# A change to a kernel

A Trainium2 kernel in raw Bass. Each change is traced through the code before it is run; then its result is given, and at the end why.

## The inputs

From the reference program:

~~~python
kernel_name = 'mk_vit_tower_d1_tok_img768_r4_7ef2d5'
~~~

The reference program's inputs, by name, type and shape:

~~~text
x: float32 [64, 224, 224, 3]
L0_tok_W: float32 [768, 192]
L0_tok_b: float32 [192]
L0_attn_W_A: float32 [192, 12]
L0_attn_W_V: float32 [192, 192]
L0_attn_W_proj: float32 [192, 192]
L0_attn_b_proj: float32 [192]
L0_ffn_slot_params: float32 [192, 8, 4]
L0_ffn_scale: float32 []
L0_ffn_W_down: float32 [8, 192, 24]
L0_ffn_b_down: float32 [8, 24]
L0_ffn_W_up: float32 [8, 24, 192]
L0_ffn_b_up: float32 [8, 192]
~~~

## The kernel

This version passes the check below. Parts that the changes do not touch are left out, as marked.

~~~python
import numpy as np
from contextlib import ExitStack
import concourse.bass as bass
from concourse import mybir
from concourse.alu_op_type import AluOpType as ALU
F32 = mybir.dt.float32
ACT = mybir.ActivationFunctionType
AX = mybir.AxisListType
IMAGES, SIDE, PATCH, COLORS = 64, 224, 16, 3
GRID = SIDE // PATCH
TOK = GRID * GRID
HALF = TOK // 2
QTR = HALF // 2
DIM = 192
CH = DIM // 2
PIX = PATCH * COLORS
PDIM = PATCH * PIX
KQ = PDIM // 128
HEADS = 12
HD = DIM // HEADS
GI = 8
GROUPS = IMAGES // GI
GROWS = GI * GRID
QI = 4
NE, NP = 8, 4
SLOTS = NE * NP
HID = DIM // 8
LN_EPS, L2_EPS = 1e-5, 1e-6
VECTOR_LINKS = 33
def tables():
    j = np.arange(HALF)[:, None]
    k_even, k_odd = 2 * np.arange(QTR), 2 * np.arange(QTR) + 1
    def cos_sin(tokens, cos_k, sin_k):
        w = 2 * np.pi / TOK
        return np.cos(w * tokens * cos_k), np.sin(w * tokens * sin_k)
    k = np.concatenate([k_even, k_odd])
    even_c, even_s = cos_sin(j, k_even[None], k_even[None])
    even_s[:, 0] = (-1.0) ** j[:, 0]
    odd_c, odd_s = cos_sin(j, k_odd[None], k_odd[None])
    forward = np.stack([np.concatenate([even_c, even_s], 1), np.concatenate([odd_c, odd_s], 1)], 1)
    t = np.arange(TOK)
    inv_c, inv_s = cos_sin(t[None], k[:, None], k[:, None])
    weight = np.where(k == 0, 1.0, 2.0)[:, None] / TOK
    inv_c, inv_s = inv_c * weight, inv_s * weight
    inv_s[0] = (-1.0) ** t / TOK
    inverse = np.stack([inv_c, inv_s], 1)
    all_c, all_s = cos_sin(t[:, None], k[None], k[None])
    own_s = all_c.copy()
    own_s[:, 0] = (-1.0) ** t
    heads = np.stack([all_c, own_s, -all_s], 1) / TOK
    heads = heads.reshape(2, HALF, 3, HALF).transpose(1, 0, 2, 3)
    mask = np.zeros((128, 2, NE, NP))
    one = np.zeros((128, 1))
    for n in range(NE):
        mask[32 * (n % 4):32 * (n % 4) + HID + 1, n // 4, n, :] = 1.0
        one[32 * (n % 4) + HID] = 1.0
    out = {"ident": np.eye(128), "forward": forward, "inverse": inverse, "heads": heads,
           "mask": mask.reshape(128, 2, SLOTS), "one": one}
    return {n: np.ascontiguousarray(a, dtype=np.float32) for n, a in out.items()}
def build(nc, x, tok_W, tok_b, W_A, W_V, W_proj, b_proj, slot_params, scale, W_down, b_down, W_up,
          b_up, t_ident, t_forward, t_inverse, t_heads, t_mask, t_one, out):
    ctx = ExitStack()
    with ctx:
        def sb(name, shape):
            return ctx.enter_context(nc.sbuf_tensor(name, shape, F32))
        def sem(name):
            return ctx.enter_context(nc.semaphore(name))
# ... lines 68 to 73 left out
        w_tok = sb("w_tok", [128, KQ, DIM])
        b_tok = sb("b_tok", [GROWS, DIM])
        w_a = sb("w_a", [CH, 2, 32])
        w_v = sb("w_v", [CH, 2, DIM])
# ... lines 78 to 87 left out
        b_dn = sb("b_dn", [128, 2])
        x_raw = [sb(f"x_raw{i}", [GROWS, PATCH, GRID // 2 * PIX]) for i in range(2)]
        x_pat = [sb(f"x_pat{i}", [GROWS, PDIM]) for i in range(2)]
        x_t = [sb(f"x_t{i}", [128, KQ, GROWS]) for i in range(2)]
        h_rows = sb("h_rows", [GROWS, GRID, DIM])
        h = sb("h", [HALF, 2, GI, DIM])
        h1 = sb("h1", [HALF, 2, GI, DIM])
# ... lines 95 to 104 left out
        z_t = [sb(f"z_t{i}", [HALF, 2, 128]) for i in range(2)]
        coef = [sb(f"coef{i}", [HALF, 4, QI, HEADS]) for i in range(2)]
        v_own = [sb(f"v_own{i}", [HALF, 2, DIM]) for i in range(2)]
        v_cross = [sb(f"v_cross{i}", [HALF, 2, DIM]) for i in range(2)]
# ... lines 109 to 115 left out
        d_t = [sb(f"d_t{i}", [HALF, 2, 128]) for i in range(2)]
        c_s = [sb(f"c_s{i}", [HALF, 2 * QI, SLOTS]) for i in range(2)]
        c_e = [sb(f"c_e{i}", [HALF, 2 * QI, SLOTS]) for i in range(2)]
        c_n = [sb(f"c_n{i}", [HALF, 2 * QI, SLOTS]) for i in range(2)]
        c_m = sb("c_m", [HALF, 2, 3, 2 * QI])
        c_t = [sb(f"c_t{i}", [128, 2, HALF]) for i in range(2)]
        xs = [sb(f"xs{i}", [128, DIM]) for i in range(2)]
        xs_t = sb("xs_t", [CH, 2, GI, NE, NP])
        hid = sb("hid", [128, 2, GI * NP])
        hid1 = sb("hid1", [128, 2, GI * NP])
        hid_blk = sb("hid_blk", [128, 2, GI, NE, NP])
        y_blk = [sb(f"y_blk{i}", [128, QI, DIM]) for i in range(2)]
        o_sb = [sb(f"o_sb{i}", [HALF, 2, QI, DIM]) for i in range(2)]
        bank = [ctx.enter_context(nc.psum_tensor(f"bank{i}", [128, 512], F32)) for i in range(8)]
        TR, HB, P = bank[0:2], bank[2:4], bank[4:8]
        s_embed = sem("s_embed")
        s_const = sem("s_const")
        s_zero = sem("s_zero")
        s_pool = sem("s_pool")
        s_ready = sem("s_ready")
        s_x = [sem(f"s_x{i}") for i in range(2)]
        s_pat = sem("s_pat")
        s_tr = sem("s_tr")
        s_xt = sem("s_xt")
        s_tok = sem("s_tok")
        s_rows = sem("s_rows")
        s_h = sem("s_h")
        s_var = sem("s_var")
        s_rstd = sem("s_rstd")
        s_xln = sem("s_xln")
        s_sd = sem("s_sd")
        s_A = sem("s_A")
        s_spec = sem("s_spec")
        s_zp = sem("s_zp")
        s_za = sem("s_za")
        s_zv = sem("s_zv")
        s_B = sem("s_B")
        s_v = sem("s_v")
        s_u = sem("s_u")
        s_E = sem("s_E")
        s_mix = sem("s_mix")
        s_D = sem("s_D")
# ... lines 158 to 186 left out
        s_vl = sem("s_vl")
        x_v = x.rearrange("b (i r) (s w) c -> s (b i) r (w c)", r=PATCH, s=2)
        out_v = out.rearrange("(q b) (c p) d -> q p c b d", b=QI, p=HALF)
        first = [
            (ident[:, :], t_ident), (w_tok[:, :, :], tok_W.rearrange("(q p) e -> p q e", p=128)),
            (b_tok[:, :], tok_b.rearrange("(o e) -> o e", o=1).to_broadcast([GROWS, DIM])),
        ]
        consts = [
# ... lines 195 to 202 left out
        padded = [(w_a[:, :, 0:HEADS], W_A.rearrange("(s p) e -> p s e", p=CH))]
        for s in range(2):
            padded.append((w_dn[:, s, :, 0:HID], W_down[:, s * CH:(s + 1) * CH, :].rearrange("n p m -> p n m")))
        for n in range(NE):
            at = 32 * (n % 4)
            padded.append((w_up[at:at + HID, n // 4, :], W_up[n]))
            padded.append((w_up[at + HID:at + HID + 1, n // 4, :], b_up[n:n + 1, :]))
            padded.append((b_dn[at:at + HID, n // 4:n // 4 + 1], b_down[n:n + 1, :].rearrange("o m -> m o")))
        N_CONST = 16 * (len(consts) + len(padded))
        block = ctx.enter_context(nc.Block())
        @block.sync
        def _(sp):
            def held(*values):
                return [v if isinstance(v, int) else sp.snap(v) for v in values]
            def load_x(g):
                first_row, out0, out1 = held(g * GROWS, g * GRID - 7, g * GRID)
                for s in range(2):
                    if not isinstance(g, int) or g > 0:
                        sp.wait_ge(s_pat, (out0, out1)[s])
                    sp.dma_start(x_raw[s][:, :, :], x_v[s, bass.ds(first_row, GROWS)]).then_inc(s_x[s], 16)
            def move_h(g):
                sp.wait_ge(s_rows, g * GRID + GRID)
                for b in range(GI):
                    for c in range(2):
                        r0 = b * GRID + c * (GRID // 2)
                        sp.dma_start(h[:, c, b, :], h_rows[r0:r0 + GRID // 2, :, :]).then_inc(s_h, 16)
            def store(g):
                quad0, quad1, out0, out1 = held(g * 2, g * 2 + 1, g * 8 + 4, g * 8 + 8)
                for q in range(2):
                    sp.wait_ge(s_o, (out0, out1)[q])
                    for c in range(2):
                        sp.dma_start(out_v[bass.ds((quad0, quad1)[q], 1), :, c].rearrange("o p b d -> (o p) b d"),
                                     o_sb[q][:, c, :, :]).then_inc(s_out, 16)
            for dst, src in first[:1]:
                sp.dma_start(dst, src).then_inc(s_embed, 16)
            sp.dma_start(x_raw[0][:, :, :], x_v[0, 0:GROWS]).then_inc(s_x[0], 16)
            for dst, src in first[1:]:
                sp.dma_start(dst, src).then_inc(s_embed, 16)
            sp.dma_start(x_raw[1][:, :, :], x_v[1, 0:GROWS]).then_inc(s_x[1], 16)
            for dst, src in consts:
                sp.dma_start(dst, src).then_inc(s_const, 16)
            sp.wait_ge(s_zero, 1)
            for dst, src in padded:
                sp.dma_start(dst, src).then_inc(s_const, 16)
            sp.sem_inc(s_out, 16)
            load_x(1)
            move_h(0)
            with sp.Fori(0, GROUPS - 2) as g:
                load_x(g + 2)
                move_h(g + 1)
# ... lines 253 to 255 left out
            store(GROUPS - 1)
            sp.wait_ge(s_out, 16 + GROUPS * 64)
        @block.gpsimd
        def _(pool):
# ... lines 260 to 269 left out
            def group(g):
                for q in range(2):
                    b4 = slice(q * QI, q * QI + QI)
                    pool.wait_ge(s_var, g * 2 + q + 1)
                    nc.gpsimd.tensor_tensor(sm[:, 1, :, b4], sm[:, 3, :, b4], neg_halves[0:HALF, :, b4],
                                            ALU.pow).then_inc(s_rstd, 1)
                    for b in range(q * QI, q * QI + QI):
                        pool.wait_ge(s_xln, g * GI + b + 1)
                        if b >= 4:
                            pool.wait_ge(s_A, g * GI + b - 3)
                        a = xln[b % 4]
                        nc.gpsimd.tensor_tensor(sumdif[b % 4][:, 0, :], a[:, 0, :], a[:, 1, :], ALU.add)
                        nc.gpsimd.tensor_tensor(sumdif[b % 4][:, 1, :], a[:, 0, :], a[:, 1, :],
                                                ALU.subtract).then_inc(s_sd, 1)
                def roots(q):
                    b4 = slice(q * QI, q * QI + QI)
                    pool.wait_ge(s_var2, g * 2 + q + 1)
                    nc.gpsimd.tensor_tensor(sm[:, 5, :, b4], sm[:, 2, :, b4], halves[0:HALF, :, b4], ALU.pow)
                    nc.gpsimd.tensor_tensor(sm[:, 6, :, b4], sm[:, 3, :, b4], halves[0:HALF, :, b4],
                                            ALU.pow).then_inc(s_root, 1)
                for b in range(GI):
                    pool.wait_ge(s_v, g * GI + b + 1)
                    if b >= 2:
                        pool.wait_ge(s_E, g * GI + b - 1)
                    u, a, c = u_spec[b % 2], v_own[b % 2], v_cross[b % 2]
                    nc.gpsimd.tensor_tensor(u[:, 0, :], a[:, 0, :], c[:, 1, :], ALU.add)
                    nc.gpsimd.tensor_tensor(u[:, 1, :], a[:, 1, :], c[:, 0, :], ALU.add).then_inc(s_u, 1)
                    if b == 6:
                        roots(0)
                roots(1)
            with pool.Fori(0, GROUPS - 1) as g:
                group(g)
            group(GROUPS - 1)
        @block.scalar
        def _(act):
            def x_evac(g, j):
                n = g * GRID + j
                for i in range(2):
                    if i == 0 and (j >= 2 or not isinstance(g, int) or g > 0):
                        act.wait_ge(s_tok, n - 1)
                    act.wait_ge(s_tr, 2 * n + i + 1)
                    nc.scalar.copy(x_t[j % 2][:, 3 * i:3 * i + 3, :],
                                   TR[i][:, 0:3 * GROWS].rearrange("p (q m) -> p q m", q=3)).then_inc(s_xt, 1)
            def spectra(g, b):
                act.wait_ge(s_A, g * GI + b + 1)
                nc.scalar.copy(spec[b][:, :, :],
                               P[b % 2][0:CH, 0:2 * TOK].rearrange("p (s k) -> p s k", s=2)).then_inc(s_spec, 1)
            def two_halves(bk, parts, n):
                return bk[0:parts, 0:2 * n].rearrange("p (c k) -> p c k", c=2)
            def head_step(g, q, step):
                pa, pb = (P[2], P[3]) if q == 0 else (P[0], P[1])
                act.wait_ge(s_zp, g * 10 + head_order("p", q, step) + 1)
                if step == 0:
                    nc.scalar.copy(zh[q][:, :], pa[:, 0:TOK]).then_inc(s_za, 1)
                elif step == 1:
                    nc.scalar.copy(zh_t[q][:, :, :], two_halves(pb, HALF, 128)).then_inc(s_za, 1)
                elif step == 2:
                    act.wait_ge(s_zv, g * 4 + head_order("v", q, 0) + 1)
                    nc.scalar.activation(z_e[q][:, :], pa[:, 0:TOK], ACT.Exp, bias=z_m[:, q, 0:1],
                                         accum_out=z_m[:, q, 1:2]).then_inc(s_za, 1)
                elif step == 3:
                    nc.scalar.copy(z_t[q][:, :, :], two_halves(pb, HALF, 128)).then_inc(s_za, 1)
                else:
                    c = pa[0:HALF, 0:3 * QI * HEADS].rearrange("p (k b h) -> p k b h", k=3, b=QI)
                    nc.scalar.copy(coef[q][:, 0:3, :, :], c)
                    nc.scalar.mul(coef[q][:, 3, :, :], c[:, 2], -1.0).then_inc(s_za, 1)
            def mixed(g, b):
                act.wait_ge(s_E, g * GI + b + 1)
                if b >= 2:
                    act.wait_ge(s_D, g * GI + b - 1)
                nc.scalar.copy(mix_t[b % 2][0:CH, :, :], two_halves(P[2], CH, TOK)).then_inc(s_mix, 1)
            def xn_evac(g, b):
                act.wait_ge(s_X, g * GI + b + 1)
                nc.scalar.copy(xn_t[b % 2][:, :, :], two_halves(P[b % 2], CH, TOK)).then_inc(s_xnt, 1)
            def logits(g, q):
                act.wait_ge(s_L, g * 2 + q + 1)
                nc.scalar.copy(lg[q][:, :], P[2 + q][:, 0:TOK]).then_inc(s_la, 1)
                act.wait_ge(s_lmax, g * 2 + q + 1)
                nc.scalar.activation(d_e[q][:, :], P[2 + q][:, 0:TOK], ACT.Exp, bias=d_m[:, q, 0:1],
                                     accum_out=d_m[:, q, 1:2]).then_inc(s_la, 1)
            def dispatch_evac(g, q):
                act.wait_ge(s_DT, g * 2 + q + 1)
                nc.scalar.copy(d_t[q][:, :, :], two_halves(P[1 + 2 * q], HALF, 128)).then_inc(s_dt, 1)
            def combine_exp(g, q):
                act.wait_ge(s_csub, g * 2 + q + 1)
                nc.scalar.activation(c_e[q][:, :, :], c_s[q][:, :, :], ACT.Exp).then_inc(s_cexp, 1)
            def combine_evac(g, q):
                act.wait_ge(s_CT, g * 2 + q + 1)
                nc.scalar.copy(c_t[q][:, :, :], two_halves(P[q], 128, HALF)).then_inc(s_ct, 1)
            def slots_evac(g, q):
                act.wait_ge(s_XST, g * 2 + q + 1)
                nc.scalar.copy(xs_t[:, :, q * QI:q * QI + QI].rearrange("p s b n m -> p s (b n m)"),
                               two_halves(P[2 + q], CH, 128)).then_inc(s_xst, 1)
            def gelu(g):
                act.wait_ge(s_DN, g + 1)
                for i in range(2):
                    last = nc.scalar.activation(hid[:, i, :], P[2][:, i * 32:i * 32 + 32], ACT.Gelu,
                                                bias=b_dn[:, i:i + 1])
                last.then_inc(s_gelu, 1)
            def y_evac(g, q):
                act.wait_ge(s_UP, g * 2 + q + 1)
                for b in range(QI):
                    at = slice(32 * b, 32 * b + 32)
                    last = nc.scalar.copy(y_blk[q][at, b, :], P[3 - q][at, 0:DIM])
                last.then_inc(s_yb, 1)
            def group(g, tok):
                def embed(j):
                    if tok:
                        x_evac(g + 1, j)
                for j in range(4):
                    embed(j)
                for b in range(4):
                    spectra(g, b)
                embed(4)
                head_step(g, 0, 0)
                spectra(g, 4)
                spectra(g, 5)
                head_step(g, 0, 1)
                spectra(g, 6)
                spectra(g, 7)
                head_step(g, 0, 2)
                embed(5)
                head_step(g, 1, 0)
                head_step(g, 0, 3)
                embed(6)
                head_step(g, 1, 1)
                head_step(g, 0, 4)
                head_step(g, 1, 2)
                embed(7)
                head_step(g, 1, 3)
                embed(8)
                head_step(g, 1, 4)
                embed(9)
                for b in range(GI):
                    mixed(g, b)
                embed(10)
                for b in range(GI):
                    xn_evac(g, b)
                    if b == 3:
                        logits(g, 0)
                        embed(11)
                logits(g, 1)
                dispatch_evac(g, 0)
                combine_exp(g, 0)
                embed(12)
                dispatch_evac(g, 1)
                combine_exp(g, 1)
                slots_evac(g, 0)
                embed(13)
                combine_evac(g, 0)
                slots_evac(g, 1)
                combine_evac(g, 1)
                gelu(g)
                y_evac(g, 0)
                y_evac(g, 1)
            for j in range(GRID):
                x_evac(0, j)
            act.wait_ge(s_const, N_CONST)
            with act.Fori(0, GROUPS - 1) as g:
                group(g, True)
            group(GROUPS - 1, False)
        @block.vector
        def _(dve):
            links = [0]
            def patches(g, j):
                n = g * GRID + j
                s, w = j // 7, j % 7
                if w == 0:
                    dve.wait_ge(s_x[s], 16 * g + 16)
                if j >= 2 or not isinstance(g, int) or g > 0:
                    dve.wait_ge(s_tr, 2 * n - 2)
                nc.vector.tensor_copy(x_pat[j % 2][:, :].rearrange("p (r c) -> p r c", r=PATCH),
                                      x_raw[s][:, :, w * PIX:(w + 1) * PIX]).then_inc(s_pat, 1)
            def rows(g, j):
                dve.wait_ge(s_tok, g * GRID + j + 1)
                nc.vector.tensor_tensor(h_rows[:, j, :], HB[j % 2][0:GROWS, 0:DIM], b_tok[:, :],
                                        ALU.add).then_inc(s_rows, 1)
            def group(g, tok):
                links[0] = 0
                def link(ins):
                    links[0] += 1
                    ins.then_inc(s_vl, 1)
                    dve.wait_ge(s_vl, g * VECTOR_LINKS + links[0])
                def moments(b4, eps_at):
                    me, mo = st[:, :, b4, 1], st[:, :, b4, 4]
                    nc.vector.tensor_tensor(sm[:, 0, :, b4], me, mo, ALU.add)
                    nc.vector.tensor_tensor(sm[:, 4, :, b4], me, mo, ALU.subtract)
                    link(nc.vector.tensor_tensor(sm[:, 2, :, b4], st[:, :, b4, 2], st[:, :, b4, 5], ALU.add))
                    nc.vector.tensor_scalar(sm[:, 0, :, b4], sm[:, 0, :, b4], 0.5, None, ALU.mult)
                    nc.vector.tensor_scalar(sm[:, 2, :, b4], sm[:, 2, :, b4], 1.0 / DIM, None, ALU.mult)
                    link(nc.vector.scalar_tensor_tensor(sm[:, 4, :, b4], sm[:, 4, :, b4], 0.25,
                                                        sm[:, 4, :, b4], ALU.mult, ALU.mult))
                    link(nc.vector.tensor_tensor(sm[:, 2, :, b4], sm[:, 2, :, b4], sm[:, 4, :, b4], ALU.add))
                    return nc.vector.tensor_scalar(sm[:, 3, :, b4], sm[:, 2, :, b4], LN_EPS, None, ALU.add)
                def norm_stats(q):
                    for b in range(q * QI, q * QI + QI):
                        for c in range(2):
                            last = nc.vector.bn_stats(st[:, c, b, :], h[:, c, b, :])
                    link(last)
                    moments(slice(q * QI, q * QI + QI), 3).then_inc(s_var, 1)
                def norm(b):
                    if b >= 4:
                        dve.wait_ge(s_sd, g * GI + b - 3)
                    for c in range(2):
                        last = nc.vector.tensor_scalar(xln[b % 4][:, c, :], h[:, c, b, :], sm[:, 0, c, b:b + 1],
                                                       sm[:, 1, c, b:b + 1], ALU.subtract, ALU.mult)
                    last.then_inc(s_xln, 1)
                def head_max(q):
                    dve.wait_ge(s_zp, g * 10 + head_order("p", q, 2) + 1)
                    nc.vector.tensor_reduce(z_m[:, q, 0:1], (P[2], P[0])[q][:, 0:TOK], AX.X, ALU.max,
                                            negate=True).then_inc(s_zv, 1)
                def head_norm(q):
                    dve.wait_ge(s_za, g * 10 + head_order("a", q, 2) + 1)
                    link(nc.vector.reciprocal(z_m[:, q, 2:3], z_m[:, q, 1:2]))
                    nc.vector.tensor_scalar(z_n[q][:, :], z_e[q][:, :], z_m[:, q, 2:3], None,
                                            ALU.mult).then_inc(s_zv, 1)
                def products(b):
                    q, i = b // QI, b % QI
                    dve.wait_ge(s_B, g * GI + b + 1)
                    if b >= 2:
                        dve.wait_ge(s_u, g * GI + b - 1)
                    v = P[b % 2][0:HALF, 0:2 * DIM].rearrange("p (s h d) -> p s h d", s=2, d=HD)
                    for dst, c0 in ((v_own, 0), (v_cross, 2)):
                        co = coef_view(coef[q], c0, i)
                        last = nc.vector.tensor_tensor(dst[b % 2][:, :, :].rearrange("p s (h d) -> p s h d", d=HD),
                                                       v, co, ALU.mult)
                    last.then_inc(s_v, 1)
                def residual(b):
                    dve.wait_ge(s_D, g * GI + b + 1)
                    nc.vector.tensor_tensor(h1[:, :, b, :], P[3][0:HALF, 0:2 * DIM].rearrange("p (c d) -> p c d", c=2),
                                            h[:, :, b, :], ALU.add).then_inc(s_h1, 1)
                def stats2(b):
                    dve.wait_ge(s_h1, g * GI + b + 1)
                    for c in range(2):
                        last = nc.vector.bn_stats(st[:, c, b, :], h1[:, c, b, :])
                    return last
                def norm2_var(q):
                    b4 = slice(q * QI, q * QI + QI)
                    link(moments(b4, 3))
                    nc.vector.tensor_scalar(sm[:, 2, :, b4], sm[:, 2, :, b4], float(DIM), None,
                                            ALU.mult).then_inc(s_var2, 1)
                def norm2_scale(q):
                    b4 = slice(q * QI, q * QI + QI)
                    dve.wait_ge(s_root, g * 2 + q + 1)
                    link(nc.vector.scalar_tensor_tensor(sm[:, 7, :, b4], sm[:, 6, :, b4], L2_EPS,
                                                        sm[:, 5, :, b4], ALU.mult, ALU.add))
                    link(nc.vector.reciprocal(sm[:, 1, :, b4], sm[:, 7, :, b4]))
                def unit(b):
                    for c in range(2):
                        last = nc.vector.tensor_scalar(xn[:, b, c, :], h1[:, c, b, :], sm[:, 0, c, b:b + 1],
                                                       sm[:, 1, c, b:b + 1], ALU.subtract, ALU.mult)
                    last.then_inc(s_xn, 1)
                def slot_max(q):
                    dve.wait_ge(s_L, g * 2 + q + 1)
                    dve.wait_ge(s_la, g * 4 + 2 * q + 1)
                    nc.vector.tensor_reduce(d_m[:, q, 0:1], P[2 + q][:, 0:TOK], AX.X, ALU.max,
                                            negate=True).then_inc(s_lmax, 1)
                def slot_recip(q):
                    dve.wait_ge(s_la, g * 4 + 2 * q + 2)
                    link(nc.vector.reciprocal(d_m[:, q, 2:3], d_m[:, q, 1:2]))
                def combine_sub(q):
                    dve.wait_ge(s_LT, g * 2 + q + 1)
                    l_t = P[q][0:HALF, 0:256].rearrange("p (k s) -> p k s", s=SLOTS)
                    link(nc.vector.tensor_reduce(c_m[:, q, 0, :], l_t, AX.X, ALU.max))
                    nc.vector.tensor_tensor(c_s[q][:, :, :], l_t, spread(c_m[:, q, 0, :]),
                                            ALU.subtract).then_inc(s_csub, 1)
                def combine_norm(q):
                    dve.wait_ge(s_cexp, g * 2 + q + 1)
                    link(nc.vector.tensor_reduce(c_m[:, q, 1, :], c_e[q][:, :, :], AX.X, ALU.add))
                    link(nc.vector.reciprocal(c_m[:, q, 2, :], c_m[:, q, 1, :]))
                    nc.vector.tensor_tensor(c_n[q][:, :, :], c_e[q][:, :, :], spread(c_m[:, q, 2, :]),
                                            ALU.mult).then_inc(s_cn, 1)
                def slot_inputs(q):
                    dve.wait_ge(s_XS, g * 2 + q + 1)
                    nc.vector.tensor_scalar(xs[q][:, :], P[2 + q][:, 0:DIM], d_m[:, q, 2:3], None,
                                            ALU.mult).then_inc(s_xs, 1)
                def hidden_blocks():
                    dve.wait_ge(s_gelu, g + 1)
                    link(nc.vector.tensor_scalar(hid1[:, :, :], hid[:, :, :], one[:, 0:1], None, ALU.add))
                    for i in range(2):
                        last = nc.vector.tensor_tensor(hid_blk[:, i], over_experts(hid1[:, i, :]),
                                                       over_images(mask[:, i, :]), ALU.mult)
                    last.then_inc(s_blk, 1)
                def output(u):
                    q, c, pair = u // 4, (u // 2) % 2, u % 2
                    if u % 4 == 0:
                        dve.wait_ge(s_out, 16 + 64 * g)
                    dve.wait_ge(s_Y, g * 8 + u + 1)
                    b0 = q * QI + 2 * pair
                    nc.vector.tensor_tensor(o_sb[q][:, c, 2 * pair:2 * pair + 2, :],
                                            P[u % 2][0:HALF, 0:2 * DIM].rearrange("p (b d) -> p b d", b=2),
                                            h1[:, c, b0:b0 + 2, :], ALU.add).then_inc(s_o, 1)
                def fill(j):
                    if tok:
                        if j < GRID:
                            patches(g + 1, j)
                        if j >= 2:
                            rows(g + 1, j - 2)
                fill(0)
                fill(1)
                dve.wait_ge(s_h, 256 * g + 256)
                norm_stats(0)
                fill(2)
                fill(3)
                dve.wait_ge(s_rstd, g * 2 + 1)
                norm(0)
                norm(1)
                norm(2)
                norm(3)
                norm_stats(1)
                fill(4)
                dve.wait_ge(s_rstd, g * 2 + 2)
                for b in range(4, 8):
                    norm(b)
                fill(5)
                head_max(0)
                fill(6)
                head_norm(0)
                fill(7)
                head_max(1)
                fill(8)
                head_norm(1)
                fill(9)
                products(0)
                products(1)
                fill(10)
                for b in range(2, GI):
                    products(b)
                    residual(b - 2)
                    last = stats2(b - 2)
                    if b == 5:
                        link(last)
                        norm2_var(0)
                norm2_scale(0)
                unit(0)
                unit(1)
                residual(6)
                stats2(6)
                unit(2)
                unit(3)
                fill(11)
                residual(7)
                link(stats2(7))
                norm2_var(1)
                slot_max(0)
                fill(12)
                norm2_scale(1)
                for b in range(4, 8):
                    unit(b)
                slot_recip(0)
                slot_max(1)
                combine_sub(0)
                slot_recip(1)
                fill(13)
                slot_inputs(0)
                combine_sub(1)
                combine_norm(0)
                fill(14)
                slot_inputs(1)
                combine_norm(1)
                hidden_blocks()
                if tok:
                    rows(g + 1, 13)
                for u in range(8):
                    output(u)
                assert links[0] == VECTOR_LINKS, links[0]
            dve.wait_ge(s_embed, 48)
            patches(0, 0)
            patches(0, 1)
            for j in range(GRID):
                if j + 2 < GRID:
                    patches(0, j + 2)
                rows(0, j)
            dve.wait_ge(s_const, N_CONST)
            nc.vector.tensor_tensor(slots_sq[:, :, :], slots[:, :, :], slots[:, :, :], ALU.mult).then_inc(s_ready, 1)
            dve.wait_ge(s_ready, 1)
            nc.vector.tensor_reduce(slot_norm[:, 0], slots_sq[:, :, :].rearrange("p s (n m) -> p s m n", m=NP),
                                    AX.X, ALU.add).then_inc(s_ready, 1)
            dve.wait_ge(s_ready, 3)
            nc.vector.tensor_scalar(slot_norm[:, 2], slot_norm[:, 1], L2_EPS, None, ALU.add).then_inc(s_ready, 1)
            dve.wait_ge(s_ready, 4)
            nc.vector.reciprocal(slot_norm[:, 3], slot_norm[:, 2]).then_inc(s_ready, 1)
            dve.wait_ge(s_ready, 5)
            nc.vector.tensor_scalar(slot_norm[:, 0], slot_norm[:, 3], scale_c[:, 0:1], None,
                                    ALU.mult).then_inc(s_ready, 1)
            dve.wait_ge(s_ready, 6)
            for s in range(2):
                last = nc.vector.tensor_tensor(slots_n[:, s, :].rearrange("p (n m) -> p n m", m=NP),
                                               slots[:, s, :].rearrange("p (n m) -> p n m", m=NP),
                                               slot_norm[:, 0, s, :].unsqueeze(1).to_broadcast([CH, NE, NP]), ALU.mult)
            last.then_inc(s_ready, 1)
            with dve.Fori(0, GROUPS - 1) as g:
                group(g, True)
            group(GROUPS - 1, False)
        @block.tensor
        def _(pe):
            def mm(dst, lhsT, rhs, start=True, stop=True, **kw):
                return nc.tensor.matmul(dst, lhsT, rhs, start=start, stop=stop, **kw)
            def transpose_x(g, j):
                n = g * GRID + j
                pe.wait_ge(s_pat, n + 1)
                for i in range(2):
                    if j >= 1 or not isinstance(g, int) or g > 0:
                        pe.wait_ge(s_xt, 2 * n - 1 + i)
                    for q in range(3):
                        k = 3 * i + q
                        last = nc.tensor.transpose(TR[i][:, q * GROWS:(q + 1) * GROWS],
                                                   x_pat[j % 2][:, k * 128:(k + 1) * 128],
                                                   ident[0:GROWS, 0:GROWS])
                    last.then_inc(s_tr, 1)
            def embed_x(g, j):
                n = g * GRID + j
                if j >= 2 or not isinstance(g, int) or g > 0:
                    pe.wait_ge(s_rows, n - 1)
                for k in range(KQ):
                    if k % 3 == 0:
                        pe.wait_ge(s_xt, 2 * n + 1 + k // 3)
                    last = mm(HB[j % 2][0:GROWS, 0:DIM], x_t[j % 2][:, k, :], w_tok[:, k, :],
                              start=(k == 0), stop=(k == KQ - 1))
                last.then_inc(s_tok, 1)
            def group(g, tok):
                def tr(j):
                    if tok:
                        transpose_x(g + 1, j)
                def em(j):
                    if tok:
                        embed_x(g + 1, j)
                def forward(b):
                    pe.wait_ge(s_sd, g * GI + b + 1)
                    if b >= 2:
                        pe.wait_ge(s_spec, g * GI + b - 1)
                    dst = P[b % 2][0:CH, 0:2 * TOK].rearrange("p (s c k) -> p s c k", s=2, c=2)
                    for s in range(2):
                        for e in range(2):
                            last = mm(dst[:, s, :, e * QTR:(e + 1) * QTR], sumdif[b % 4][:, e, s * CH:(s + 1) * CH],
                                      fwd[:, e, :])
                    last.then_inc(s_A, 1)
                def head_step(q, step):
                    pa, pb = (P[2], P[3]) if q == 0 else (P[0], P[1])
                    if step == 0:
                        pe.wait_ge(s_spec, g * GI + 4 * q + 4)
                        for i in range(QI):
                            for s in range(2):
                                last = mm(pa[32 * i:32 * i + 32, 0:TOK], w_a[:, s, :], spec[4 * q + i][:, s, :],
# ... lines 714 to 723 left out
                    elif step == 3:
                        pe.wait_ge(s_zv, g * 4 + head_order("v", q, 1) + 1)
                        for c in range(2):
                            last = nc.tensor.transpose(pb[0:HALF, c * 128:(c + 1) * 128],
                                                       z_n[q][:, c * HALF:(c + 1) * HALF], ident[:, :])
                    else:
                        pe.wait_ge(s_za, g * 10 + head_order("a", q, 3) + 1)
                        for k in range(3):
# ... lines 732 to 736 left out
                def values(b):
                    if b < 2:
                        pe.wait_ge(s_za, g * 10 + 10)
                    else:
                        pe.wait_ge(s_v, g * GI + b - 1)
                    for c in range(2):
                        for s in range(2):
                            last = mm(P[b % 2][0:HALF, c * DIM:(c + 1) * DIM], spec[b][:, s, c * HALF:(c + 1) * HALF],
                                      w_v[:, s, :], start=(s == 0), stop=(s == 1))
                    last.then_inc(s_B, 1)
                def inverse(b):
                    pe.wait_ge(s_u, g * GI + b + 1)
                    if b >= 1:
                        pe.wait_ge(s_mix, g * GI + b)
                    for s in range(2):
                        for c in range(2):
                            last = mm(P[2][0:CH, s * TOK:(s + 1) * TOK], u_spec[b % 2][:, c, s * CH:(s + 1) * CH],
                                      inv[:, c, :], start=(c == 0), stop=(c == 1))
                    last.then_inc(s_E, 1)
                def project(b):
                    pe.wait_ge(s_mix, g * GI + b + 1)
                    if b >= 1:
                        pe.wait_ge(s_h1, g * GI + b)
                    for c in range(2):
                        tk = slice(c * HALF, (c + 1) * HALF)
                        mm(P[3][0:HALF, c * DIM:(c + 1) * DIM], mix_t[b % 2][0:CH, 0, tk], w_p[0:CH, 0, :], stop=False)
                        last = mm(P[3][0:HALF, c * DIM:(c + 1) * DIM], mix_t[b % 2][:, 1, tk], w_p[:, 1, :],
                                  start=False)
                    last.then_inc(s_D, 1)
                def turn_units(b):
                    pe.wait_ge(s_xn, g * GI + b + 1)
                    if b >= 2:
                        pe.wait_ge(s_xnt, g * GI + b - 1)
                    for s in range(2):
                        for c in range(2):
                            at = s * TOK + c * HALF
                            last = nc.tensor.transpose(P[b % 2][0:CH, at:at + HALF], xn[:, b, c, s * CH:(s + 1) * CH],
                                                       ident[0:HALF, 0:HALF])
                    last.then_inc(s_X, 1)
                def logits(b):
                    q, i = b // QI, b % QI
                    pe.wait_ge(s_xnt, g * GI + b + 1)
                    for s in range(2):
                        last = mm(P[2 + q][32 * i:32 * i + 32, 0:TOK], slots_n[:, s, :], xn_t[b % 2][:, s, :],
                                  start=(s == 0), stop=(s == 1))
                    if i == QI - 1:
                        last.then_inc(s_L, 1)
                def turn_logits(q):
                    pe.wait_ge(s_la, g * 4 + 2 * q + 1)
                    for c in range(2):
                        last = nc.tensor.transpose(P[q][0:HALF, c * 128:(c + 1) * 128],
                                                   lg[q][:, c * HALF:(c + 1) * HALF], ident[:, :])
                    last.then_inc(s_LT, 1)
                def turn_dispatch(q):
                    pe.wait_ge(s_la, g * 4 + 2 * q + 2)
                    for c in range(2):
                        last = nc.tensor.transpose(P[1 + 2 * q][0:HALF, c * 128:(c + 1) * 128],
                                                   d_e[q][:, c * HALF:(c + 1) * HALF], ident[:, :])
                    last.then_inc(s_DT, 1)
                def slot_inputs(q):
                    pe.wait_ge(s_dt, g * 2 + q + 1)
                    for i in range(QI):
                        for c in range(2):
                            last = mm(P[2 + q][32 * i:32 * i + 32, 0:DIM], d_t[q][:, c, 32 * i:32 * i + 32],
                                      xn[:, 4 * q + i, c, :], start=(c == 0), stop=(c == 1))
                    last.then_inc(s_XS, 1)
                def turn_slots(q):
                    pe.wait_ge(s_xs, g * 2 + q + 1)
                    for s in range(2):
                        last = nc.tensor.transpose(P[2 + q][0:CH, s * 128:(s + 1) * 128],
                                                   xs[q][:, s * CH:(s + 1) * CH], ident[:, :])
                    last.then_inc(s_XST, 1)
                def turn_combine(q):
                    pe.wait_ge(s_cn, g * 2 + q + 1)
                    for c in range(2):
                        last = nc.tensor.transpose(P[q][:, c * HALF:(c + 1) * HALF],
                                                   c_n[q][:, c * QI:(c + 1) * QI, :].rearrange("p b s -> p (b s)"),
                                                   ident[0:HALF, 0:HALF])
                    last.then_inc(s_CT, 1)
                def expert_down():
                    pe.wait_ge(s_xst, g * 2 + 2)
                    for n in range(NE):
                        i = n // 4
                        for s in range(2):
                            last = mm(P[2][32 * (n % 4):32 * (n % 4) + 32, 32 * i:32 * i + 32].rearrange(
                                "p (b m) -> p b m", m=NP), w_dn[:, s, n, :], xs_t[:, s, :, n, :],
                                start=(s == 0), stop=(s == 1))
                    last.then_inc(s_DN, 1)
                def expert_up(q):
                    if q == 0:
                        pe.wait_ge(s_blk, g + 1)
                    for i in range(2):
                        last = mm(P[3 - q][:, 0:DIM], hid_blk[:, i, 4 * q:4 * q + 4].rearrange("p b n m -> p (b n m)"),
                                  w_up[:, i, :], start=(i == 0), stop=(i == 1))
                    last.then_inc(s_UP, 1)
                def combine(u):
                    q, c, pair = u // 4, (u // 2) % 2, u % 2
                    if u == 0:
                        pe.wait_ge(s_ct, g * 2 + 2)
                        pe.wait_ge(s_yb, g * 2 + 1)
                    if u == 4:
                        pe.wait_ge(s_yb, g * 2 + 2)
                    if u >= 2:
                        pe.wait_ge(s_o, g * 8 + u - 1)
                    mm(P[u % 2][0:HALF, 0:2 * DIM], c_t[q][:, c, :],
                       y_blk[q][:, 2 * pair:2 * pair + 2, :].rearrange("p b d -> p (b d)")).then_inc(s_Y, 1)
                def fill(j):
                    tr(j)
                    if j >= 1:
                        em(j - 1)
                for j in range(4):
                    fill(j)
                for b in range(4):
                    forward(b)
                fill(4)
                head_step(0, 0)
                forward(4)
# ... lines 854 to 857 left out
                head_step(0, 2)
                fill(5)
                head_step(1, 0)
                head_step(0, 3)
                fill(6)
                head_step(1, 1)
                head_step(0, 4)
                head_step(1, 2)
                fill(7)
                head_step(1, 3)
                fill(8)
                head_step(1, 4)
                values(0)
                values(1)
                fill(9)
                for b in range(GI):
                    inverse(b)
                    if b + 2 < GI:
                        values(b + 2)
                    if b >= 1:
                        project(b - 1)
                    if b == 6:
                        tr(10)
                em(9)
                project(7)
                for q in range(2):
                    turn_units(4 * q)
                    for b in range(4 * q + 1, 4 * q + 4):
                        turn_units(b)
                        logits(b - 1)
                    logits(4 * q + 3)
                    if q == 0:
                        fill(11)
                turn_logits(0)
                turn_dispatch(0)
                fill(12)
                slot_inputs(0)
                turn_logits(1)
                turn_dispatch(1)
                turn_slots(0)
                fill(13)
                slot_inputs(1)
                turn_combine(0)
                turn_slots(1)
                turn_combine(1)
                expert_down()
                em(13)
                expert_up(0)
                expert_up(1)
                for u in range(8):
                    combine(u)
            pe.wait_ge(s_embed, 48)
            transpose_x(0, 0)
            for j in range(GRID):
                if j + 1 < GRID:
                    transpose_x(0, j + 1)
                embed_x(0, j)
# ... lines 915 to 920 left out
HEAD_STEPS = [(0, 0), (0, 1), (0, 2), (1, 0), (0, 3), (1, 1), (0, 4), (1, 2), (1, 3), (1, 4)]
HEAD_VECTOR = [(0, 0), (0, 1), (1, 0), (1, 1)]
def head_order(engine, q, step):
    return (HEAD_VECTOR if engine == "v" else HEAD_STEPS).index((q, step))
def coef_view(c, first, image):
    v = c[:, first:first + 2, image, :]
    return v.unsqueeze(3).to_broadcast([HALF, 2, HEADS, HD])
def spread(v):
    return v.unsqueeze(2).to_broadcast([HALF, 2 * QI, SLOTS])
def over_experts(v):
    return v.rearrange("p (b o m) -> p b o m", o=1, m=NP).to_broadcast([128, GI, NE, NP])
def over_images(v):
    return v.rearrange("p (o n m) -> p o n m", o=1, m=NP).to_broadcast([128, GI, NE, NP])
_INS = ["x", "L0_tok_W", "L0_tok_b", "L0_attn_W_A", "L0_attn_W_V", "L0_attn_W_proj", "L0_attn_b_proj",
        "L0_ffn_slot_params", "L0_ffn_scale", "L0_ffn_W_down", "L0_ffn_b_down", "L0_ffn_W_up", "L0_ffn_b_up"]
def kernel(**inputs):
# ... lines 937 to 940 left out
    for name in _INS:
        a = np.ascontiguousarray(inputs[name])
        if a.ndim == 0 or name == "L0_ffn_scale":
            a = a.reshape(1, 1)
        arrays[f"in_{name}"] = a
    for name, a in tables().items():
        arrays[f"table_{name}"] = a
    for name, a in arrays.items():
        args.append(nc.dram_tensor(name, a.shape, mybir.dt.from_np(a.dtype), kind="ExternalInput").ap())
    args.append(nc.dram_tensor("out", (IMAGES, TOK, DIM), F32, kind="ExternalOutput").ap())
# ... lines 951 to 954 left out
~~~

## The check

Each version is built for the chip and then run in the instruction-level simulator with its race detector on. The run must end, and the outputs must be finite and agree with the reference within bounds. A version can fail by a data race, a semaphore race, a deadlock, NaN or inf, wrong values, a read of memory that it has not written, or a refusal by the build. The simulator fills memory that was never written with NaN and refuses most reads of bytes that still belong to an earlier tile.

## Change 1, to the kernel above

~~~diff
--- before.py
+++ after.py
@@ -25,6 +25,8 @@
 NE, NP = 8, 4
 SLOTS = NE * NP
 HID = DIM // 8
+J_ACT = 4
+J_VEC = GRID - J_ACT
 LN_EPS, L2_EPS = 1e-5, 1e-6
 VECTOR_LINKS = 33
 def tables():
@@ -134,12 +136,13 @@
         s_pool = sem("s_pool")
         s_ready = sem("s_ready")
         s_x = [sem(f"s_x{i}") for i in range(2)]
-        s_pat = sem("s_pat")
+        s_pat_a = sem("s_pat_a")
+        s_pat_v = sem("s_pat_v")
         s_tr = sem("s_tr")
         s_xt = sem("s_xt")
         s_tok = sem("s_tok")
         s_rows = sem("s_rows")
-        s_h = sem("s_h")
+        s_h = [sem(f"s_hq{i}") for i in range(2)]
         s_var = sem("s_var")
         s_rstd = sem("s_rstd")
         s_xln = sem("s_xln")
@@ -215,17 +218,17 @@
             def held(*values):
                 return [v if isinstance(v, int) else sp.snap(v) for v in values]
             def load_x(g):
-                first_row, out0, out1 = held(g * GROWS, g * GRID - 7, g * GRID)
+                first_row, out0, out1 = held(g * GROWS, g * J_VEC - GRID // 2, g * J_VEC)
                 for s in range(2):
                     if not isinstance(g, int) or g > 0:
-                        sp.wait_ge(s_pat, (out0, out1)[s])
+                        sp.wait_ge(s_pat_v, (out0, out1)[s])
                     sp.dma_start(x_raw[s][:, :, :], x_v[s, bass.ds(first_row, GROWS)]).then_inc(s_x[s], 16)
             def move_h(g):
                 sp.wait_ge(s_rows, g * GRID + GRID)
                 for b in range(GI):
                     for c in range(2):
                         r0 = b * GRID + c * (GRID // 2)
-                        sp.dma_start(h[:, c, b, :], h_rows[r0:r0 + GRID // 2, :, :]).then_inc(s_h, 16)
+                        sp.dma_start(h[:, c, b, :], h_rows[r0:r0 + GRID // 2, :, :]).then_inc(s_h[b // QI], 16)
             def store(g):
                 quad0, quad1, out0, out1 = held(g * 2, g * 2 + 1, g * 8 + 4, g * 8 + 8)
                 for q in range(2):
@@ -294,8 +297,7 @@
                     u, a, c = u_spec[b % 2], v_own[b % 2], v_cross[b % 2]
                     nc.gpsimd.tensor_tensor(u[:, 0, :], a[:, 0, :], c[:, 1, :], ALU.add)
                     nc.gpsimd.tensor_tensor(u[:, 1, :], a[:, 1, :], c[:, 0, :], ALU.add).then_inc(s_u, 1)
-                    if b == 6:
-                        roots(0)
+                roots(0)
                 roots(1)
             with pool.Fori(0, GROUPS - 1) as g:
                 group(g)
@@ -310,6 +312,11 @@
                     act.wait_ge(s_tr, 2 * n + i + 1)
                     nc.scalar.copy(x_t[j % 2][:, 3 * i:3 * i + 3, :],
                                    TR[i][:, 0:3 * GROWS].rearrange("p (q m) -> p q m", q=3)).then_inc(s_xt, 1)
+            def patches(g, j):
+                if j == 0:
+                    act.wait_ge(s_x[0], 16 * g + 16)
+                nc.scalar.copy(x_pat[j % 2][:, :].rearrange("p (r c) -> p r c", r=PATCH),
+                               x_raw[0][:, :, j * PIX:(j + 1) * PIX]).then_inc(s_pat_a, 1)
             def spectra(g, b):
                 act.wait_ge(s_A, g * GI + b + 1)
                 nc.scalar.copy(spec[b][:, :, :],
@@ -372,12 +379,19 @@
                     at = slice(32 * b, 32 * b + 32)
                     last = nc.scalar.copy(y_blk[q][at, b, :], P[3 - q][at, 0:DIM])
                 last.then_inc(s_yb, 1)
+            def first_columns(g):
+                patches(g, 0)
+                patches(g, 1)
+                for j in range(J_ACT):
+                    x_evac(g, j)
+                    if j + 2 < J_ACT:
+                        patches(g, j + 2)
             def group(g, tok):
                 def embed(j):
                     if tok:
                         x_evac(g + 1, j)
-                for j in range(4):
-                    embed(j)
+                if tok:
+                    first_columns(g + 1)
                 for b in range(4):
                     spectra(g, b)
                 embed(4)
@@ -422,7 +436,8 @@
                 gelu(g)
                 y_evac(g, 0)
                 y_evac(g, 1)
-            for j in range(GRID):
+            first_columns(0)
+            for j in range(J_ACT, GRID):
                 x_evac(0, j)
             act.wait_ge(s_const, N_CONST)
             with act.Fori(0, GROUPS - 1) as g:
@@ -434,12 +449,11 @@
             def patches(g, j):
                 n = g * GRID + j
                 s, w = j // 7, j % 7
-                if w == 0:
+                if j in (J_ACT, 7):
                     dve.wait_ge(s_x[s], 16 * g + 16)
-                if j >= 2 or not isinstance(g, int) or g > 0:
-                    dve.wait_ge(s_tr, 2 * n - 2)
+                dve.wait_ge(s_tr, 2 * n - 2)
                 nc.vector.tensor_copy(x_pat[j % 2][:, :].rearrange("p (r c) -> p r c", r=PATCH),
-                                      x_raw[s][:, :, w * PIX:(w + 1) * PIX]).then_inc(s_pat, 1)
+                                      x_raw[s][:, :, w * PIX:(w + 1) * PIX]).then_inc(s_pat_v, 1)
             def rows(g, j):
                 dve.wait_ge(s_tok, g * GRID + j + 1)
                 nc.vector.tensor_tensor(h_rows[:, j, :], HB[j % 2][0:GROWS, 0:DIM], b_tok[:, :],
@@ -561,21 +575,20 @@
                                             h1[:, c, b0:b0 + 2, :], ALU.add).then_inc(s_o, 1)
                 def fill(j):
                     if tok:
-                        if j < GRID:
+                        if J_ACT <= j < GRID:
                             patches(g + 1, j)
                         if j >= 2:
                             rows(g + 1, j - 2)
-                fill(0)
-                fill(1)
-                dve.wait_ge(s_h, 256 * g + 256)
+                dve.wait_ge(s_h[0], 128 * g + 128)
                 norm_stats(0)
                 fill(2)
-                fill(3)
                 dve.wait_ge(s_rstd, g * 2 + 1)
                 norm(0)
                 norm(1)
+                fill(3)
                 norm(2)
                 norm(3)
+                dve.wait_ge(s_h[1], 128 * g + 128)
                 norm_stats(1)
                 fill(4)
                 dve.wait_ge(s_rstd, g * 2 + 2)
@@ -600,17 +613,17 @@
                     if b == 5:
                         link(last)
                         norm2_var(0)
+                residual(6)
+                stats2(6)
                 norm2_scale(0)
                 unit(0)
                 unit(1)
-                residual(6)
-                stats2(6)
+                residual(7)
+                link(stats2(7))
+                norm2_var(1)
                 unit(2)
                 unit(3)
                 fill(11)
-                residual(7)
-                link(stats2(7))
-                norm2_var(1)
                 slot_max(0)
                 fill(12)
                 norm2_scale(1)
@@ -634,10 +647,8 @@
                     output(u)
                 assert links[0] == VECTOR_LINKS, links[0]
             dve.wait_ge(s_embed, 48)
-            patches(0, 0)
-            patches(0, 1)
             for j in range(GRID):
-                if j + 2 < GRID:
+                if J_ACT <= j + 2 < GRID:
                     patches(0, j + 2)
                 rows(0, j)
             dve.wait_ge(s_const, N_CONST)
@@ -667,7 +678,10 @@
                 return nc.tensor.matmul(dst, lhsT, rhs, start=start, stop=stop, **kw)
             def transpose_x(g, j):
                 n = g * GRID + j
-                pe.wait_ge(s_pat, n + 1)
+                if j < J_ACT:
+                    pe.wait_ge(s_pat_a, g * J_ACT + j + 1)
+                else:
+                    pe.wait_ge(s_pat_v, g * J_VEC + j - J_ACT + 1)
                 for i in range(2):
                     if j >= 1 or not isinstance(g, int) or g > 0:
                         pe.wait_ge(s_xt, 2 * n - 1 + i)
@@ -888,9 +902,10 @@
                     logits(4 * q + 3)
                     if q == 0:
                         fill(11)
+                        tr(12)
                 turn_logits(0)
                 turn_dispatch(0)
-                fill(12)
+                em(11)
                 slot_inputs(0)
                 turn_logits(1)
                 turn_dispatch(1)
~~~

### Trace

1. The diff, hunk by hunk.
   - Constants: `J_ACT = 4`, `J_VEC = 10`.
   - `s_pat` splits into `s_pat_a` and `s_pat_v`. `s_h` becomes a list of two.
   - `load_x` waits on `s_pat_v` at `g*10-7` and `g*10`, before refilling `x_raw[0]` and `x_raw[1]`.
   - `move_h` increments `s_h[b // QI]`, with source `h_rows` and destination `h`.
   - Pool: `roots(0)` moves after all eight image trips.
   - Scalar: new `patches` (reads `x_raw[0]`, writes `x_pat`) and `first_columns`, used in the prologue and in `group`.
   - Vector: `patches` runs only for j from 4 to 13, and its `s_x` wait sits at j=4 and j=7.
   - Vector group: `fill(0)` and `fill(1)` go. The `s_h` wait is split, with `fill(2)` and `fill(3)` between the halves.
   - Vector: `residual(6)`, `residual(7)`, `stats2` and `norm2_var(1)` move around `norm2_scale(0)`. The prologue patches shrink.
   - Tensor: `transpose_x` picks its semaphore by j. `tr(12)` moves before `turn_logits(0)`, leaving `em(11)` behind.

2. Patch counts. Scalar increments `s_pat_a` 4 times a group. For g=0, j=3 the PE waits for 4; for g=7, j=3 it waits for 32, and 8 groups give 32. Vector increments `s_pat_v` 10 times a group. For g=0, j=4 the wait is 1; for g=1, j=13 it is 10+13-4+1=20; for g=7 it is 80. Each semaphore has one incrementing engine, so no count can be filled by the other.

3. Is `x_raw[0]` overwritten while Scalar still reads it? `load_x(1)`, s=0, waits `s_pat_v >= 3`, meaning Vector columns 4, 5 and 6. Column 5 waited `s_tr >= 2*5-2 = 8`, which is transposes of columns 0 to 3. Transpose 3 waited `s_pat_a >= 4`, so all four Scalar reads had completed. For s=1 the wait is 10, covering columns 7 to 13. The chain through `s_tr` holds.

4. Can the new Scalar `patches` overwrite a live `x_pat`? For j=2 and j=3, it follows `x_evac(g, j-2)`, which waited `s_tr >= 2n+2` for that column; both transposes into `TR[0]` and `TR[1]` are then finished. For j=0 and j=1 of group g+1, Scalar has already run `x_evac` of column 13 of group g, whose wait covers columns 12 and 13. Vector column 4 waits 2n-2, i.e. column 2 transposed. The operands are SBUF to SBUF fp32, legal on Scalar. `x_raw[0]` is waited for with `s_x[0] >= 16*g+16`, and the next load cannot be issued until step 3's chain has run. Those waits suffice.

5. Deadlock in the prologue? PE order: transposes 0 and 1, embed 0, transpose 2, embed 1, transpose 3, embed 2 (needs `s_rows >= 1`), transpose 4 (needs Vector patch 4). Vector runs rows 0, rows 1, then patch 4 at `s_tr >= 6`. Transpose 2 comes earlier on the PE, so it progresses. Scalar `x_evac(0,2)` needs `s_tok >= 1`, available after embed 0.

6. `s_h` counts. `b // QI` is 0 for b=0..3: 4*2 DMAs at 16 is 128, and the same for the other list entry. Waits `128*g+128` need the full count of each half. `h` is read by `norm_stats(0)` only for b 0..3 and by `norm_stats(1)` for 4..7, after its own wait. The new-group DMAs into `h` wait for `s_rows >= g*14+14`, whose last increment is `rows(g+1,13)`, after all `residual` reads on Vector. The destination side closes.

7. The source side of the same DMAs is `h_rows`. Who overwrites it, and what did the old wait also guard? Formerly `dve.wait_ge(s_h, 256 * g + 256)` stood before `fill(2)`, so all 16 reads of `h_rows` were complete before `rows(g+1, 0)`. Now, with g=0, Vector does:
   - `dve.wait_ge(s_h[0], 128)`, covering b=0..3, source rows 0 to 55;
   - `norm_stats(0)`;
   - `fill(2)`, whose `rows(1, 0)` writes `h_rows[:, 0, :]`, all 112 partitions, column 0;
   - `fill(3)` after `norm(1)`, writing `h_rows[:, 1, :]`;
   - only then `dve.wait_ge(s_h[1], 128)`.
   The DMAs for b=4..7 read `h_rows[r0:r0+7, :, :]` with r0 from 56 to 105, all 14 columns, including columns 0 and 1. The bytes overlap on partitions 56 to 111.

8. Does another path order those reads before `rows(1, 0)`? It waits `s_tok >= 15`, from `embed_x(1, 0)`, which needs `s_xt` and `s_rows >= 13`; those come from `x_raw`, transposes and the Vector engine. `load_x(1)` is issued before `move_h(0)`, so `s_x` says nothing of the later DMAs. `s_rstd` for the first half depends on `s_var` alone. Nothing waits on `s_h[1]` elsewhere. The completion of b=0..3 does not imply that of b=4..7: by the Trainium skill's DMA page, the usable ordering is the completion semaphore. The write and reads are unordered, in every loop trip.

9. Remaining places. Pool `roots(0)` runs after u_spec 7; Vector reaches `norm2_scale(0)` after `residual(6)`, which needs `project(6)`, itself needing only `s_mix`, `s_h1` and the finished u_spec trips. No cycle. `norm2_var(1)` writes image columns 4..7 of `sm`, while `roots(0)` touches 0..3.

10. `tr(12)` waits for Vector patch 12, which follows `slot_max(0)`; that needs `logits(3)`, earlier on the PE, and Scalar's `s_la`. It also needs `s_xt` of column 11, evacuated at `embed(11)` once `s_lmax` is set by `slot_max(0)`. `em(11)` needs rows of column 9 only. No cycle. The link calls remain 33, only reordered.

11. Weighing. Patches and counts close, and no cycle shows in the visible lines. The `h_rows` overwrite in the first trip lacks an ordering on any schedule, so a race detector should report it before values matter. The forecast is a data race between the Vector `rows(1, 0)` write and the second-half `move_h(0)` reads.

Verdict before the run: it fails with a data race (chance of passing: 4 in 100).

### Result

The version failed with a data race.

~~~text
RaceCondition: Single-core race (core 0)
WRITE(h_rows) without proper synchronization with prior op READ(h_rows) that updates s_hq1 to 16, but this WRITE only waited on s_hq1 >= 0. The prior op is SDMA packets on HWDGE queue of SP (qSPDynamicHW) engines 0,1,2,3,4,5,6 (#52 on engine 0).
Prior Instruction I-109 :  SP DMACopy out=[dt.float32@h_set+768:[[3072, 98], [1, 1], [1, 192]]] in=[dt.float32@h_rows_set+150528:[[2688, 7], [192, 14], [1, 192]]] queue=qSPDynamicHW mode=Copy oob_is_err=True cce_op=AluOpType.bypass single_packet=False ant_dge_precooked=False  update:S[s_hq1]+=16
Current Instruction I-1085 : DVE TensorTensor wait:S[s_tok]>=R[DVE_tmp_1082] out=[dt.float32@h_rows_set:[[2688, 112], [1, 192]]] in=[dt.float32@bank2_set:[[512, 112], [1, 192]], dt.float32@b_tok_set:[[192, 112], [1, 192]]] op=AluOpType.add  update:S[s_rows]++1
~~~

## Trying a fix

Step 7 found this fault: I-109 is the `b=4`, `c=0` move, whose source offset 150528 is row 56, and I-1085 is `rows(1, 0)`. The `s_h[1]` wait must precede `fill(2)`; placing it after `norm_stats(0)` keeps the split.

~~~diff
--- before.py
+++ after.py
@@ -582,4 +582,5 @@
                 dve.wait_ge(s_h[0], 128 * g + 128)
                 norm_stats(0)
+                dve.wait_ge(s_h[1], 128 * g + 128)
                 fill(2)
                 dve.wait_ge(s_rstd, g * 2 + 1)
@@ -589,5 +590,4 @@
                 norm(2)
                 norm(3)
-                dve.wait_ge(s_h[1], 128 * g + 128)
                 norm_stats(1)
                 fill(4)
~~~

Both semaphores are now full before `rows(g + 1, 0)`, so all 16 reads of `h_rows` are complete. The counts stay 128 per half. The moves wait only for rows of their own group, written before this point, so no cycle arises. The remaining risk is a second fault hidden by the first, in the new Scalar patches or the reordered `tr(12)`; their waits close on recount. Chance of passing: 90 in 100.

The patched version passed the check.

The pass confirms that all reads of `h_rows` now end before `rows(g + 1, 0)`; that version was not run on a chip. The patch cures the fault. It gives up the overlap of `norm(0)` to `norm(3)` with the second-half moves. Moving `fill(2)` and `fill(3)` below the late `s_h[1]` wait would, by the code, keep that overlap; no run tested it. The try's "The moves wait only for rows of their own group" holds for the wait in `move_h` alone: in SP's order the moves of groups 0 to 6 also stand behind the `s_pat_v` waits of a `load_x`, which count patches that Vector makes before this point. Lines 253 to 255, also on SP, are not printed, so for them the absence of a cycle rests on the passing run.

## Why change 1 failed

The Trainium skill's DMA page decides it: only a DMA's full completion count shows that its data has landed, and nothing waited for the count on `s_h[1]` before `rows(g + 1, 0)`. Before the change, `dve.wait_ge(s_h, 256 * g + 256)` stood ahead of `fill(2)` and covered all the moves. On a chip, next-group rows could therefore be copied into `h`; how often is not run.

The trace in hindsight. The trace's forecast was right, by the real cause; steps 7 and 8 decided it.

Step 6, "wait for `s_rows >= g*14+14`, whose last increment is `rows(g+1,13)`", is false: that increment is `rows(g,13)`; `rows(g+1,13)` brings the count to (g+2)*14.

Step 10, "`em(11)` needs rows of column 9 only", is false: `embed_x` also waits for `s_xt` at 2n+1 and 2n+2, column 11's own evacuations. `embed(11)` supplies them, so no cycle follows.

The patched version keeps the `x_pat`, `s_pat_v`, `roots(0)` and `tr(12)` changes, and its pass settles those doubts for the checker.

To carry over. When one completion semaphore of SP's DMAs is split by destination half, check the source buffer as well: each compute overwrite of the source must still be ordered, by a wait or a chain of waits, after the completion of every part whose reads it touches, even if the destination halves are consumed separately.
